# Attention phase: step order written out per engine, and the output-projection accumulation split over VectorE, ScalarE and GpSimd

A Trainium2 kernel in raw Bass, reviewed for correctness before it was run.

## The reference

~~~python
import numpy as np
import jax
import jax.numpy as jnp
def _softmax(x, axis=-1):
    return jax.nn.softmax(x, axis=axis)
def _gelu(x):
    return jax.nn.gelu(x, approximate=True)
def _silu(x):
    return jax.nn.silu(x)
def _sigmoid(x):
    return jax.nn.sigmoid(x)
def _layernorm(x, axis=-1, eps=1e-05):
    m = jnp.mean(x, axis=axis, keepdims=True)
    v = jnp.var(x, axis=axis, keepdims=True)
    return (x - m) / jnp.sqrt(v + eps)
def _scatter_add(tgt, idx, src, axis=0):
    return tgt.at[idx].add(src)
def _segment_sum(src, seg, n):
    return jax.ops.segment_sum(src, seg, n)
kernel_name = 'mk_early_fusion_d1_tok_img768_r4_c3cc66'
def setup_inputs(seed: int=0):
    np.random.seed(seed)
    _w = jnp.asarray
    def _rec_inputs():
        import jax
        import jax.numpy as jnp
        _rk = jax.random.key(seed)
        x = 1.64766e-05 + 1.00005 * jax.random.normal(jax.random.fold_in(_rk, 1), (8, 3, 512, 192), jnp.float32)
        txt = -0.000331106 + 0.408041 * jax.random.normal(jax.random.fold_in(_rk, 2), (8, 32, 192), jnp.float32)
        return (x, txt)
    x, txt = _rec_inputs()
    def _L0_tok_setup():
        import jax, jax.numpy as jnp
        import numpy as np
        NUM_BANDS = 6
        D_MODEL = 192
        B, N = (2, 512)
        IN_FEATURES = 3 * NUM_BANDS * 2 * D_MODEL
        key = jax.random.key(seed)
        k_xyz, k_w = jax.random.split(key)
        xyz = jax.random.normal(k_xyz, (B, 3, N, D_MODEL), dtype=jnp.float32)
        freq_bands = 2.0 ** jnp.linspace(0.0, NUM_BANDS - 1, NUM_BANDS).astype(jnp.float32)
        bound = 1.0 / np.sqrt(IN_FEATURES)
        W = jax.random.uniform(k_w, (D_MODEL, IN_FEATURES), dtype=jnp.float32, minval=-bound, maxval=bound)
        return {'xyz': xyz, 'freq_bands': freq_bands, 'W': W}
    _L0_tok_all = _L0_tok_setup()
    _L0_tok_in = {k: v for k, v in _L0_tok_all.items() if k in ('freq_bands', 'W')}
    del _L0_tok_all
    def _L0_attn_setup():
        import jax, jax.numpy as jnp
        import numpy as np
        INIT_STD = 0.05
        key = jax.random.key(seed)
        k1, k2, k3 = jax.random.split(key, 3)
        b, p, d = (2, 512, 192)
        h, n = (12, 64)
        x = jax.random.normal(k1, (b, p, d), dtype=jnp.float32)
        w_qkv = INIT_STD * jax.random.normal(k2, (h, 3, d, n), dtype=jnp.float32)
        w_o = INIT_STD * jax.random.normal(k3, (h * n, d), dtype=jnp.float32)
        return {'x': x, 'w_qkv': w_qkv, 'w_o': w_o}
    _L0_attn_all = _L0_attn_setup()
    _L0_attn_in = {k: v for k, v in _L0_attn_all.items() if k in ('w_qkv', 'w_o')}
    del _L0_attn_all
    def _L0_ffn_setup():
        import jax, jax.numpy as jnp
        import numpy as np
        key = jax.random.key(seed)
        ks = jax.random.split(key, 6)
        B, N, D, E, S, H = (4, 1024, 192, 4, 256, 768)
        sc = lambda d: 1.0 / np.sqrt(d)
        return {'x': jax.random.normal(ks[0], (B, N, D), dtype=jnp.float32), 'phi': jax.random.normal(ks[1], (E, S, D), dtype=jnp.float32) * sc(D), 'w1': jax.random.normal(ks[2], (E, D, H), dtype=jnp.float32) * sc(D), 'b1': jnp.zeros((E, H), dtype=jnp.float32), 'w2': jax.random.normal(ks[3], (E, H, D), dtype=jnp.float32) * sc(H), 'b2': jnp.zeros((E, D), dtype=jnp.float32)}
    _L0_ffn_all = _L0_ffn_setup()
    _L0_ffn_in = {k: v for k, v in _L0_ffn_all.items() if k in ('phi', 'w1', 'b1', 'w2', 'b2')}
    del _L0_ffn_all
    return {'x': x, 'txt': txt, 'L0_tok_freq_bands': _L0_tok_in['freq_bands'], 'L0_tok_W': _L0_tok_in['W'], 'L0_attn_w_qkv': _L0_attn_in['w_qkv'], 'L0_attn_w_o': _L0_attn_in['w_o'], 'L0_ffn_phi': _L0_ffn_in['phi'], 'L0_ffn_w1': _L0_ffn_in['w1'], 'L0_ffn_b1': _L0_ffn_in['b1'], 'L0_ffn_w2': _L0_ffn_in['w2'], 'L0_ffn_b2': _L0_ffn_in['b2']}
def reference(x, txt, L0_tok_freq_bands, L0_tok_W, L0_attn_w_qkv, L0_attn_w_o, L0_ffn_phi, L0_ffn_w1, L0_ffn_b1, L0_ffn_w2, L0_ffn_b2):
    import jax
    import jax.numpy as jnp
    def _L0_tok_ref(xyz, freq_bands, W):
        import jax, jax.numpy as jnp
        import numpy as np
        NUM_BANDS = 6
        D_MODEL = 192
        B, N = (2, 512)
        IN_FEATURES = 3 * NUM_BANDS * 2 * D_MODEL
        b, c, n, d = xyz.shape
        xb = 2.0 * jnp.pi * xyz[..., None] * freq_bands
        feat = jnp.concatenate([jnp.sin(xb), jnp.cos(xb)], axis=-1)
        feat = feat.reshape(b, n, -1)
        return jnp.einsum('bnf,of->bno', feat, W)
    def _L0_attn_ref(x, w_qkv, w_o):
        import jax, jax.numpy as jnp
        import numpy as np
        INIT_STD = 0.05
        head_dim = w_qkv.shape[-1]
        qkv = jnp.einsum('bpv,havn->bhapn', x, w_qkv)
        q, k, v = (qkv[:, :, 0], qkv[:, :, 1], qkv[:, :, 2])
        scale = jnp.sqrt(jnp.asarray(head_dim, dtype=x.dtype))
        scores = jnp.einsum('bhqn,bhkn->bhqk', q, k) / scale
        attn = jax.nn.softmax(scores, axis=-1)
        out = jnp.einsum('bhqk,bhkn->bhqn', attn, v)
        b, h, p, n = out.shape
        out = out.transpose(0, 2, 1, 3).reshape(b, p, h * n)
        return jnp.einsum('bpi,ij->bpj', out, w_o)
    def _L0_ffn_ref(x, phi, w1, b1, w2, b2):
        import jax, jax.numpy as jnp
        import numpy as np
        logits = jnp.einsum('bnd,esd->bnes', x, phi)
        B, N, E, S = logits.shape
        dispatch = jax.nn.softmax(logits, axis=1)
        combine = jax.nn.softmax(logits.reshape(B, N, E * S), axis=-1).reshape(B, N, E, S)
        slots = jnp.einsum('bnd,bnes->besd', x, dispatch)
        h = jax.nn.gelu(jnp.einsum('besd,edh->besh', slots, w1) + b1[None, :, None, :])
        y = jnp.einsum('besh,ehd->besd', h, w2) + b2[None, :, None, :]
        out = jnp.einsum('besd,bnes->bnd', y, combine)
        return out
    h = _L0_tok_ref(x, L0_tok_freq_bands, L0_tok_W)
    h = jnp.concatenate([h, txt], axis=1)
    h = h + _L0_attn_ref(_layernorm(h, axis=-1), L0_attn_w_qkv, L0_attn_w_o)
    h = h + _L0_ffn_ref(_layernorm(h, axis=-1), L0_ffn_phi, L0_ffn_w1, L0_ffn_b1, L0_ffn_w2, L0_ffn_b2)
    return h
_drawn_inputs = setup_inputs
def setup_inputs(seed=0):
    import zlib
    import numpy as np
    out = dict(_drawn_inputs(seed))
    spreads = {'L0_ffn_b1': (0.0, 0.1), 'L0_ffn_b2': (0.0, 0.1)}
    factors = {'L0_ffn_phi': 4.714}
    for name, (base, spread) in spreads.items():
        noise = np.random.default_rng([zlib.crc32(name.encode()), seed]).standard_normal(out[name].shape)
        drawn = base * np.exp(spread * noise) if base else spread * noise
        out[name] = jnp.asarray(drawn.astype(out[name].dtype))
    for name, factor in factors.items():
        out[name] = (out[name] * factor).astype(out[name].dtype)
    return out
~~~

## The kernel before

This version passed the check below.

Parts that the change does not touch are left out, as marked.

~~~python
from contextlib import ExitStack
import concourse.bass as bass
from concourse import mybir
F32 = mybir.dt.float32
F32R = mybir.dt.float32r
ACT = mybir.ActivationFunctionType
ALU = mybir.AluOpType
AXX = mybir.AxisListType.X
AXXY = mybir.AxisListType.XY
P = 128
NB, NX, NT, D = 8, 512, 32, 192
N = NX + NT
TQ = [128, 128, 128, 128, 32]
NTILE = len(TQ)
HALF = N // 2
D1 = D - P
BANDS = 6
CH = 5
NKU = (CH - 1) * 2 * BANDS + BANDS
EPS = 1e-5
MAGIC = 12582912.0
TWO_PI = 6.2831845
HALF_PI = 1.5707963
NH, HD = 12, 64
NP = NH // 2
NE, NS, FH = 4, 256, 768
ES = NE * NS
NM = ES // P
FM = FH // P
class Tally:
    def __init__(self, sem, per):
        self.sem, self.per = sem, per
    def start(self, eng, ahead=0):
        if self.per > ahead:
            eng.sem_inc(self.sem, self.per - ahead)
    def wait(self, eng, it, k):
        eng.wait_ge(self.sem, it * self.per + (self.per + k))
def tok_phase(nc, sem, h, aps):
    x_d, w_d, f_d, txt_d = aps
    NU = CH * 3
    SLOTS = 3
# ... lines 42 to 44 left out
    with ExitStack() as ctx:
        def sb(name, shape, dt=F32):
            return ctx.enter_context(nc.sbuf_tensor(name, shape, dt))
# ... lines 48 to 56 left out
        acc = [ctx.enter_context(nc.psum_tensor(f"tok_acc{t}", [P, 512], F32)) for t in range(4)]
# ... lines 58 to 73 left out
        def _(sp):
# ... lines 75 to 82 left out
            with sp.Fori(0, NB - 1) as b:
                for c in range(CH):
                    src = x_d[bass.ds(b + 1, 1), c].rearrange("o p n -> (o p) n")
                    x_used.wait(sp, b, c + 1)
                    sp.dma_start(x[:, c, :], src).then_inc(x_in[c].sem, 16)
            sp.wait_ge(w_in, 16)
            sp.wait_ge(txt_in, 16)
        @block.vector
        def _(dve):
# ... lines 92 to 99 left out
            with dve.Fori(0, NB) as b:
                for u in range(NU):
# ... lines 102 to 105 left out
                    for jj in range(2):
                        j = 2 * jp + jj
                        dve.tensor_scalar(shifted[:, jj, :], x[:, c, :], freq[:, j:j + 1], MAGIC,
                                          ALU.mult, ALU.add).then_inc(shifted_ok.sem, 1)
                    shifted_ok.wait(dve, b, 2 * u + 2)
                    dve.tensor_scalar(whole[:, :, :], shifted[:, :, :], MAGIC, None,
# ... lines 112 to 121 left out
                    if c < CH - 1:
                        dve.scalar_tensor_tensor(absturn[:, s, :, :], turn[:, s, :, :], -1.0, turn[:, s, :, :],
                                                 ALU.mult, ALU.max).then_inc(abs_ok.sem, 1)
                    else:
                        dve.scalar_tensor_tensor(turn[D1:P, s, :, :], turn[D1:P, s, :, :], -1.0,
# ... lines 127 to 131 left out
        def _(act):
# ... lines 133 to 135 left out
            with act.Fori(0, NB) as b:
                for u in range(NU):
                    c, s = u // 3, u % SLOTS
                    feat_used.wait(act, b, u - SLOTS + 1)
                    if c < CH - 1:
                        turn_ok.wait(act, b, 2 * u + 2)
                        act.activation(feat[:, s, 0, :, :], turn[:, s, :, :], ACT.Sin,
                                       scale=TWO_PI).then_inc(feat_ok.sem, 1)
                        abs_ok.wait(act, b, u + 1)
                        act.activation(feat[:, s, 1, :, :], absturn[:, s, :, :], ACT.Sin, bias=sc[:, 2:3],
                                       scale=-TWO_PI).then_inc(feat_ok.sem, 1)
                    else:
                        abs_ok.wait(act, b, u + 1)
                        act.activation(feat[:, s, 0, :, :], turn[:, s, :, :], ACT.Sin, bias=sc[:, 1:2],
                                       scale=sc[:, 0:1]).then_inc(feat_ok.sem, 1)
                for t in range(4):
                    if t < 3:
# ... lines 153 to 155 left out
                    act.activation(h[:, bass.ds(b * NTILE + t, 1), :].rearrange("p o d -> p (o d)"),
                                   acc[t][:, 0:D], ACT.Copy).then_inc(acc_out.sem, 1)
        @block.tensor
        def _(pe):
# ... lines 160 to 162 left out
            with pe.Fori(0, NB) as b:
                k = 0
                for u in range(NU):
# ... lines 166 to 177 left out
                    last.then_inc(feat_used.sem, 1)
def rows_of(h, batch, t, c0=0, c1=D):
    rows = h[0:TQ[t], bass.ds(batch * NTILE + t, 1), c0:c1]
    return rows.rearrange("p o d -> p (o d)")
class LayerNorm:
# ... lines 183 to 193 left out
    def sums(self, dve, batch, t):
        dve.bn_stats(self.stats[0:TQ[t], t, :], rows_of(self.h, batch, t)).then_inc(self.stats_ok.sem, 1)
    def moments(self, dve, it, t):
        self.stats_ok.wait(dve, it, t + 1)
        take_wait(dve, self.taken)
        dve.bn_aggr(self.mv[0:TQ[t], t, :], self.stats[0:TQ[t], t, :]).then_inc(self.mv_ok.sem, 1)
    def scale(self, pool, it):
        self.mv_ok.wait(pool, it, NTILE)
        take_wait(pool, self.taken)
        pool.tensor_scalar(self.rstd[:, 0, :], self.mv[:, :, 1], EPS, None, ALU.add).then_inc(self.rstd_ok.sem, 1)
        self.rstd_ok.wait(pool, it, 1)
        pool.tensor_tensor(self.rstd[:, 1, :], self.rstd[:, 0, :], self.rstd[:, 2, :],
                           ALU.pow).then_inc(self.rstd_ok.sem, 1)
# ... lines 207 to 209 left out
            last = dve.tensor_scalar(self.hn[0:TQ[t], t, o:o + c1 - c0], rows_of(self.h, batch, t, c0, c1),
                                     self.mv[0:TQ[t], t, 0:1], self.rstd[0:TQ[t], 1, t:t + 1],
                                     ALU.subtract, ALU.mult)
        last.then_inc(self.hn_ok.sem, 1)
    def whole(self, dve, it, batch):
        for t in range(NTILE):
            self.sums(dve, batch, t)
        for t in range(NTILE):
            self.moments(dve, it, t)
        for t in range(NTILE):
            self.apply(dve, it, batch, t)
def ahead(it):
    return isinstance(it, int)
def take_wait(eng, taken):
    eng.sem_inc(taken, 1)
def attn_order():
    steps = []
    for n in range(NH + 2):
        old, older = 0 <= n - 1 < NH, 0 <= n - 2 < NH
        for i in range(NTILE):
            if i == 1 and older:
                steps.append(("PV", n - 2, 4))
            if n < NH:
                steps.append(("S", n, i))
            if n == 0:
                steps.append(("V", i))
            if old:
                steps += [("T", n - 1, u) for u in {0: [], 1: [0, 1], 2: [2], 3: [3], 4: [4, 5]}[i]]
            if i == 0 and older:
                steps += [("PV", n - 2, 2), ("PV", n - 2, 3)]
            if i >= 3 and old:
                steps.append(("PV", n - 1, i - 3))
            if i == (0 if n % 2 else 2) and n // 2 + 1 < NP:
                steps.append(("QK", n // 2 + 1, n % 2))
            if i in (2, 3) and n == 10:
                steps.append(("TR", i - 2))
            if i in (2, 3) and n == 11:
                steps.append(("QK", 0, i - 2))
            if i == 3 and older:
                steps.append(("Y", n - 2))
            if n in (6, 7, 8):
                steps.append((("LS", "LM", "LA")[n - 6], i))
    return steps
def swapped(steps, first, second):
    out, at = [], None
    for s in steps:
        if s[0] == first and at is not None:
            out.insert(at, s)
            at += 1
        else:
            out.append(s)
            at = len(out) - 1 if s[0] == second else None
    return out
def attn_phase(nc, sem, h, aps):
    w0_d, w1_d, wo_d = aps
    W3 = 3 * NH * HD
    steps = attn_order()
    slot_of = {s: i for i, s in enumerate(x for x in steps if x[0] in ("TR", "QK", "S", "Y"))}
    bank_of = {s: i for i, s in enumerate(x for x in steps if x[0] in ("T", "Y"))}
    slot_users = list(slot_of)
    act_steps = swapped(steps, "T", "S")
    PRO = [("TR", 0), ("TR", 1), ("QK", 0, 0), ("QK", 0, 1)]
    qk_index = {s: i for i, s in enumerate(x for x in steps if x[0] == "QK")}
    NSLOT, NBANK = len(slot_of), len(bank_of)
    with ExitStack() as ctx:
        def sb(name, shape, dt=F32):
            return ctx.enter_context(nc.sbuf_tensor(name, shape, dt))
        def ps(name, shape):
            return ctx.enter_context(nc.psum_tensor(name, shape, F32))
        ident = sb("at_ident", [P, P])
        hn = sb("at_hn", [P, NTILE, 2 * P])
        stats = sb("at_stats", [P, NTILE, 6])
        mv = sb("at_mv", [P, NTILE, 2])
        rstd = sb("at_rstd", [P, 3, NTILE])
        x0h, x0l, x1s = (sb(n, [P, N], F32R) for n in ("at_x0h", "at_x0l", "at_x1s"))
        w0h, w0l, w1h = (sb(n, [P, W3], F32R) for n in ("at_w0h", "at_w0l", "at_w1h"))
        w1l = sb("at_w1l", [D1, W3], F32R)
        woh, wol = (sb(n, [P, NH, D], F32R) for n in ("at_woh", "at_wol"))
        qk_h = sb("at_qk_h", [P, 2, N], F32R)
        q_l = sb("at_q_l", [P, N], F32R)
        k_l = sb("at_k_l", [P, 2, N], F32R)
        q_s = sb("at_q_s", [P, 2, 2, N], F32R)
        k_s = sb("at_k_s", [P, 2, 2, N], F32R)
        v_s = sb("at_v_s", [P, NTILE, NH, 2 * HD], F32R)
        prob = sb("at_prob", [P, 2, NTILE, N])
        pt_h, pt_l = (sb(n, [P, NTILE, N], F32R) for n in ("at_pt_h", "at_pt_l"))
        o_h, o_l = (sb(n, [P, N], F32R) for n in ("at_o_h", "at_o_l"))
        negmax, rowsum, rinv = (sb(n, [P, NH, NTILE]) for n in ("at_negmax", "at_rowsum", "at_rinv"))
        slots = [ps(f"at_slot{i}", [P, 2, 512]) for i in range(2)]
        banks = [ps(f"at_bank{i}", [P, 512]) for i in range(2)]
        o_ps = ps("at_o", [P, 2, 512])
        stage = prob[:, :, :, :].rearrange("p a t n -> p (a t n)")
        w_in = [sem(f"at_w_in{i}") for i in range(3)]
        ident_ok = sem("at_ident_ok")
        w_hi, w_lo, w_sent = sem("at_w_hi"), sem("at_w_lo"), sem("at_const")
        ln = LayerNorm(sem, "at_ln", h, hn, stats, mv, rstd)
        slot_full = Tally(sem("at_slot_full"), NSLOT)
        bank_full = Tally(sem("at_bank_full"), NBANK)
        o_full = Tally(sem("at_o_full"), NH)
        v_full = Tally(sem("at_v_full"), NTILE)
        tr_h, tr_l = Tally(sem("at_tr_h"), 2), Tally(sem("at_tr_l"), 2)
        v_h, v_l = Tally(sem("at_v_h"), NTILE), Tally(sem("at_v_l"), NTILE)
        proj_h, proj_l = Tally(sem("at_proj_h"), NH), Tally(sem("at_proj_l"), NH)
        stacked = [Tally(sem(f"at_stacked{i}"), NP // 2 * 128) for i in range(2)]
        max_ok = Tally(sem("at_max_ok"), NH * NTILE)
        exp_ok = Tally(sem("at_exp_ok"), NH * NTILE)
        ptr_h, ptr_l = Tally(sem("at_ptr_h"), NH * 6), Tally(sem("at_ptr_l"), NH * 6)
        out_h, out_l = Tally(sem("at_out_h"), NH), Tally(sem("at_out_l"), NH)
        rinv_ok = Tally(sem("at_rinv_ok"), NH)
        added = Tally(sem("at_added"), 2 * NH)
        taken = sem("at_taken")
        pro_full = sem("at_pro_full")
        block = ctx.enter_context(nc.Block())
        def stack_count(p):
            return (p + 1) // 2 * 128
        def pair_before(p):
            return (p - 1) % NP
        def full_wait(eng, it, step):
            if ahead(it):
                eng.wait_ge(pro_full, PRO.index(step) + 1)
            else:
                slot_full.wait(eng, it, slot_of[step] + 1)
        def transposed(dst, k, i):
            bank = banks[k % 2]
            if i == 0:
# ... lines 335 to 337 left out
            return [(dst[0:kw, i - 1, 0:NX], bank[0:kw, :])]
        def slot_view(k, tq, width):
            return slots[k % 2][0:tq, :, 0:width]
        def v_halves(t):
            return [o_ps[:, a, :] for a in range(2)] if t % 2 == 0 else [banks[a][:, :] for a in range(2)]
        def wait_slot_free(eng, b, k):
            for back in range(1, NSLOT + 1):
                if (k - back) % NSLOT % 2 == k % 2:
                    break
            unit = slot_users[(k - back) % NSLOT]
            kind = unit[0]
            tally, count = {
                "TR": lambda: (tr_l, unit[1] + 1),
                "QK": lambda: (proj_l, qk_index[unit] + 1),
                "S": lambda: (exp_ok, unit[1] * NTILE + unit[2] + 1),
                "Y": lambda: (added, 2 * unit[1] + 1),
            }[kind]()
            tally.wait(eng, b, count - (tally.per if k < back else 0))
        def wait_bank_free(eng, b, k):
            prev = (k - 2) % NBANK
            unit = list(bank_of)[prev]
            if unit[0] == "T":
                ptr_l.wait(eng, b, unit[1] * 6 + unit[2] + 1 - (ptr_l.per if k < 2 else 0))
            else:
                added.wait(eng, b, 2 * unit[1] + 2 - (added.per if k < 2 else 0))
        @block.sync
        def _(sp):
            stacked[0].start(sp, 128)
            stacked[1].start(sp)
            sp.dma_start(stage[:, 0:W3], w0_d).then_inc(w_in[0], 16)
            sp.dma_start(stage[:, W3:2 * W3], w1_d).then_inc(w_in[1], 16)
            sp.wait_ge(w_lo, 2)
            sp.dma_start(stage[:, 0:NH * D], wo_d).then_inc(w_in[2], 16)
            def stack(it, p):
                s = stacked[p % 2].sem
                a, z = slice(0, HD), slice(HD, P)
                proj_l.wait(sp, it, qk_index[("QK", p, 0)] + 1)
                for dst, src in ((q_s[a, p % 2, 0], qk_h[a, 0]), (q_s[z, p % 2, 0], q_l[a]),
                                 (q_s[z, p % 2, 1], qk_h[z, 0]), (q_s[a, p % 2, 1], q_l[z])):
                    sp.dma_start(dst.bitcast(F32), src.bitcast(F32)).then_inc(s, 16)
                proj_h.wait(sp, it, qk_index[("QK", p, 1)] + 1)
                for dst, src in ((k_s[a, p % 2, 0], qk_h[a, 1]), (k_s[z, p % 2, 0], qk_h[a, 1]),
                                 (k_s[z, p % 2, 1], qk_h[z, 1]), (k_s[a, p % 2, 1], qk_h[z, 1])):
                    sp.dma_start(dst.bitcast(F32), src.bitcast(F32)).then_inc(s, 16)
            stack(-1, 0)
            with sp.Fori(0, NB) as b:
                for p in [*range(1, NP), 0]:
                    stack(b, p)
            sp.wait_ge(stacked[0].sem, (NB + 1) * stacked[0].per)
        @block.gpsimd
        def _(pool):
            ln.rstd_ok.start(pool, 2)
            pool.memset(ident[:, :], 0.0).then_inc(ident_ok, 1)
            pool.memset(rstd[:, :, :], -0.5).then_inc(ident_ok, 1)
            pool.memset(mv[:, :, :], 1.0).then_inc(ident_ok, 1)
            pool.memset(rowsum[:, :, :], 1.0).then_inc(ident_ok, 1)
            pool.wait_ge(ident_ok, 4)
            pool.affine_select(out=ident[:, :], in_=ident[:, :], compare_op=ALU.not_equal, fill=1.0, base=0,
                               pattern=[[-1, P]], channel_multiplier=1).then_inc(ident_ok, 1)
            ln.scale(pool, -1)
            with pool.Fori(0, NB) as b:
                ln.scale(pool, b)
        @block.scalar
        def _(act):
            for s in (v_h, exp_ok, ptr_h, out_h):
                s.start(act)
            tr_h.start(act, 2)
            proj_h.start(act, 2)
            act.wait_ge(w_in[0], 16)
            act.activation(w0h[:, :], stage[:, 0:W3], ACT.Copy).then_inc(w_hi, 1)
            act.wait_ge(w_in[1], 16)
            act.activation(w1h[:, :], stage[:, W3:2 * W3], ACT.Copy).then_inc(w_hi, 1)
            act.wait_ge(w_in[2], 16)
            act.activation(woh[:, :, :].rearrange("p h d -> p (h d)"), stage[:, 0:NH * D],
                           ACT.Copy).then_inc(w_hi, 1)
            act.wait_ge(ident_ok, 5)
            act.wait_ge(w_lo, 3)
            def run(order, b):
                for step in order:
                    kind = step[0]
                    if kind == "TR":
                        full_wait(act, b, step)
                        src = slots[slot_of[step] % 2][:, :, :].rearrange("p a n -> p (a n)")[:, 0:N]
                        act.activation((x1s if step[1] else x0h)[:, :], src, ACT.Copy).then_inc(tr_h.sem, 1)
                    elif kind == "V":
                        t = step[1]
                        v_full.wait(act, b, t + 1)
                        for a in range(2):
                            src = v_halves(t)[a][0:TQ[t], 0:6 * HD].rearrange("p (h n) -> p h n", n=HD)
                            last = act.activation(v_s[0:TQ[t], t, 6 * a:6 * a + 6, 0:HD], src, ACT.Copy)
                        last.then_inc(v_h.sem, 1)
                    elif kind == "QK":
                        p, m = step[1:]
                        full_wait(act, b, step)
                        if not ahead(b):
                            stacked[pair_before(p) % 2].wait(act, b, stack_count(pair_before(p)))
                        act.activation(qk_h[:, m, :].rearrange("p (a n) -> p a n", a=2), slot_view(slot_of[step], P, HALF),
                                       ACT.Copy, scale=(0.125 if m == 0 else 1.0)).then_inc(proj_h.sem, 1)
                    elif kind == "S":
                        n, i = step[1:]
                        tq = TQ[i]
                        max_ok.wait(act, b, n * NTILE + i + 1)
                        act.activation(prob[0:tq, n % 2, i, :].rearrange("p (a n) -> p a n", a=2),
                                       slot_view(slot_of[step], tq, HALF), ACT.Exp, bias=negmax[0:tq, n, i:i + 1],
                                       accum_out=rowsum[0:tq, n, i:i + 1]).then_inc(exp_ok.sem, 1)
                    elif kind == "T":
                        n, i = step[1:]
                        bank_full.wait(act, b, bank_of[step] + 1)
                        for dst, src in transposed(pt_h, bank_of[step], i):
                            last = act.activation(dst, src, ACT.Copy)
                        last.then_inc(ptr_h.sem, 1)
                    elif kind == "PV" and step[2] == NTILE - 1:
                        o_full.wait(act, b, step[1] + 1)
                        act.activation(o_h[:, :].rearrange("p (a n) -> p a n", a=2), o_ps[:, :, 0:HALF],
                                       ACT.Copy).then_inc(out_h.sem, 1)
            run([s for s in PRO], -1)
            with act.Fori(0, NB) as b:
                run(act_steps, b)
        @block.vector
        def _(dve):
            for s in (v_l, max_ok, ptr_l, out_l, rinv_ok, added):
                s.start(dve)
            ln.start(dve, True)
            tr_l.start(dve, 2)
            proj_l.start(dve, 2)
            dve.wait_ge(w_hi, 1)
            dve.tensor_tensor(w0l[:, :], stage[:, 0:W3], w0h[:, :].bitcast(F32), ALU.subtract).then_inc(w_lo, 1)
            dve.wait_ge(w_hi, 2)
            dve.tensor_tensor(w1l[:, :], stage[0:D1, W3:2 * W3], w1h[0:D1, :].bitcast(F32),
                              ALU.subtract).then_inc(w_lo, 1)
            dve.wait_ge(w_hi, 3)
# ... lines 469 to 472 left out
            def run(order, b):
                for step in order:
# ... lines 475 to 493 left out
                    elif kind == "V":
                        t = step[1]
                        v_h.wait(dve, b, t + 1)
                        for a in range(2):
                            src = v_halves(t)[a][0:TQ[t], 0:6 * HD].rearrange("p (h n) -> p h n", n=HD)
# ... lines 499 to 502 left out
                    elif kind == "QK":
# ... lines 504 to 506 left out
                        dve.scalar_tensor_tensor(low, slot_view(slot_of[step], P, HALF), (1.0 if m else 0.125),
                                                 qk_h[:, m, :].rearrange("p (a n) -> p a n", a=2).bitcast(F32),
                                                 ALU.mult, ALU.subtract).then_inc(proj_l.sem, 1)
                    elif kind == "S":
                        n, i = step[1:]
                        tq = TQ[i]
                        full_wait(dve, b, step)
                        dve.tensor_reduce(negmax[0:tq, n, i:i + 1], slot_view(slot_of[step], tq, HALF), AXXY,
                                          ALU.max, negate=True).then_inc(max_ok.sem, 1)
                    elif kind == "T":
                        n, i = step[1:]
                        ptr_h.wait(dve, b, n * 6 + i + 1)
                        for (dst, src), (high, _) in zip(transposed(pt_l, bank_of[step], i),
                                                         transposed(pt_h, bank_of[step], i)):
                            last = dve.tensor_tensor(dst, src, high.bitcast(F32), ALU.subtract)
                        last.then_inc(ptr_l.sem, 1)
                        if i == 0:
                            exp_ok.wait(dve, b, (n + 1) * NTILE)
                            dve.reciprocal(rinv[:, n, :], rowsum[:, n, :]).then_inc(rinv_ok.sem, 1)
                    elif kind == "PV" and step[2] == NTILE - 1:
                        out_h.wait(dve, b, step[1] + 1)
                        dve.tensor_tensor(o_l[:, :].rearrange("p (a n) -> p a n", a=2), o_ps[:, :, 0:HALF],
                                          o_h[:, :].rearrange("p (a n) -> p a n", a=2).bitcast(F32),
                                          ALU.subtract).then_inc(out_l.sem, 1)
                    elif kind == "Y":
                        n = step[1]
                        rinv_ok.wait(dve, b, n + 1)
                        added.wait(dve, b, 2 * n)
                        full_wait(dve, b, step)
                        for t, tq in enumerate(TQ):
                            if t < 4:
                                src = slots[slot_of[step] % 2][0:tq, t // 2, (t % 2) * D:(t % 2 + 1) * D]
                            else:
                                bank_full.wait(dve, b, bank_of[step] + 1)
                                src = banks[bank_of[step] % 2][0:tq, 0:D]
                            row = rows_of(h, b, t)
                            last = dve.scalar_tensor_tensor(row, src, rinv[0:tq, n, t:t + 1], row, ALU.mult, ALU.add)
                            if t >= 3:
                                last.then_inc(added.sem, 1)
            ln.whole(dve, -1, 0)
            run(PRO, -1)
            with dve.Fori(0, NB) as b:
                run(steps, b)
        @block.tensor
        def _(pe):
            for s in (slot_full, bank_full, o_full, v_full):
                s.start(pe)
            pe.wait_ge(w_lo, 3)
            pe.wait_ge(ident_ok, 5)
            def run(order, b):
                for step in order:
                    kind = step[0]
                    done = slot_full.sem if not ahead(b) else pro_full
                    if step in slot_of:
                        slot = slots[slot_of[step] % 2]
                        if not ahead(b):
                            wait_slot_free(pe, b, slot_of[step])
                        elif PRO.index(step) == 1:
                            tr_l.wait(pe, b, 1)
                        elif PRO.index(step) == 3:
                            proj_l.wait(pe, b, qk_index[step])
                    if kind == "TR":
                        m = step[1]
                        ln.hn_ok.wait(pe, b, NTILE)
                        take_wait(pe, taken)
                        flat = slot[:, :, :].rearrange("p a n -> p (a n)")
                        for t, tq in enumerate(TQ):
                            last = pe.transpose(flat[:, t * P:t * P + tq], hn[0:tq, t, m * P:(m + 1) * P],
                                                ident[0:tq, 0:tq])
                        last.then_inc(done, 1)
                    elif kind == "V":
                        t = step[1]
                        if t == 0:
                            tr_l.wait(pe, b, 0)
                            out_l.wait(pe, b, 0)
                        elif t == 1:
                            ptr_l.wait(pe, b, 0)
                            added.wait(pe, b, 0)
                        else:
                            v_l.wait(pe, b, t - 1)
                        rows = slice(t * P, t * P + TQ[t])
                        for a in range(2):
                            cols = slice(2 * NH * HD + a * 6 * HD, 2 * NH * HD + (a + 1) * 6 * HD)
                            terms = [(x0h[:, rows], w0h[:, cols]), (x0l[:, rows], w0h[:, cols]),
                                     (x0h[:, rows], w0l[:, cols]), (x1s[:, rows], w1h[:, cols]),
                                     (x1s[0:D1, rows], w1l[:, cols])]
                            for j, (lhs, rhs) in enumerate(terms):
                                last = pe.matmul(v_halves(t)[a][0:TQ[t], 0:6 * HD], lhs, rhs,
                                                 start=(j == 0), stop=(j == 4))
                        last.then_inc(v_full.sem, 1)
                    elif kind == "QK":
                        p, m = step[1:]
                        if p == 0:
# ... lines 600 to 623 left out
                    elif kind == "T":
# ... lines 625 to 627 left out
                        if k == 0:
                            v_l.wait(pe, b, NTILE)
                        exp_ok.wait(pe, b, (n + 1) * NTILE)
                        take_wait(pe, taken)
                        bank = banks[k % 2]
                        if i == 0:
# ... lines 634 to 636 left out
                        else:
                            kw = TQ[i - 1]
                            for t in range(4):
                                last = pe.transpose(bank[0:kw, t * P:(t + 1) * P],
                                                    prob[:, n % 2, t, (i - 1) * P:(i - 1) * P + kw], ident[:, :])
                        last.then_inc(bank_full.sem, 1)
                    elif kind == "PV":
                        n, t = step[1:]
# ... lines 645 to 657 left out
                    elif kind == "Y":
                        n = step[1]
                        out_l.wait(pe, b, n + 1)
                        for t, tq in enumerate(TQ):
                            if t < 4:
                                dst = slot[0:tq, t // 2, (t % 2) * D:(t % 2 + 1) * D]
                            else:
                                wait_bank_free(pe, b, bank_of[step])
                                dst = banks[bank_of[step] % 2][0:tq, 0:D]
                            rows = slice(t * P, t * P + tq)
                            for j, (lhs, rhs) in enumerate(((o_h, woh), (o_l, woh), (o_h, wol))):
                                last = pe.matmul(dst, lhs[:, rows], rhs[:, n, :], start=(j == 0), stop=(j == 2))
                            if t == 3:
                                last.then_inc(done, 1)
                        last.then_inc(bank_full.sem, 1)
            run(PRO, -1)
            with pe.Fori(0, NB) as b:
# ... lines 675 to 682 left out
def ffn_phase(nc, sem, h, aps):
    phi0_d, phi1_d, w1a_d, w1b_d, b1_d, w2_d, b2_d, out_d = aps
    order = ffn_order()
    NU = len(order)
# ... lines 687 to 695 left out
    with ExitStack() as ctx:
        def sb(name, shape, dt=F32):
            return ctx.enter_context(nc.sbuf_tensor(name, shape, dt))
# ... lines 699 to 718 left out
        slots = [ctx.enter_context(nc.psum_tensor(f"ff_slot{i}", [P, 1024], F32)) for i in range(4)]
# ... lines 720 to 747 left out
        def inverse(dve, b, m):
            disp_exp.wait(dve, b, m + 1)
            dve.reciprocal(rd[:, m:m + 1], sumd[:, m:m + 1]).then_inc(rd_ok.sem, 1)
        def normalise(eng, b, m):
            rd_ok.wait(eng, b, m + 1)
            take_wait(eng, ln.taken if m % 2 else taken)
            eng.tensor_scalar(disp[:, m, :], disp[:, m, :], rd[:, m:m + 1], None,
                              ALU.mult).then_inc((odd_ok if m % 2 else even_ok).sem, 1)
        def released(u):
            return {
# ... lines 758 to 767 left out
        def slot(u):
            return slots[place[u]]
        def full_wait(eng, it, u):
            if ahead(it):
                eng.wait_ge(pro_full, u[1] + 1)
            else:
                full.wait(eng, it, at[u] + 1)
        def slot_free(pe, b, u):
            if ahead(b):
# ... lines 777 to 784 left out
            tally, count = released(unit)
            tally.wait(pe, b, count - (tally.per if k < back else 0))
        def parts_of(e, m):
            ms, ss = slice(m * P, (m + 1) * P), slice(e * NS, (e + 1) * NS)
# ... lines 789 to 791 left out
        def _(sp):
# ... lines 793 to 800 left out
            with sp.Fori(0, NB) as b:
# ... lines 802 to 805 left out
                fin_ok.wait(sp, b, NTILE)
                take_wait(sp, taken)
                sp.dma_start(main, rows).then_inc(sent.sem, 16)
                sp.dma_start(tail, last).then_inc(sent.sem, 16)
            sp.wait_ge(sent.sem, (NB + 1) * 32)
        @block.gpsimd
        def _(pool):
            ln.rstd_ok.start(pool, 2)
            pool.memset(ident[:, :], 0.0).then_inc(const_ok, 1)
            pool.memset(rstd[:, :, :], -0.5).then_inc(const_ok, 1)
            pool.memset(mv[:, :, :], 1.0).then_inc(const_ok, 1)
            pool.memset(sumc[:, :], 1.0).then_inc(const_ok, 1)
            pool.wait_ge(const_ok, 4)
            pool.affine_select(out=ident[:, :], in_=ident[:, :], compare_op=ALU.not_equal, fill=1.0, base=0,
                               pattern=[[-1, P]], channel_multiplier=1).then_inc(const_ok, 1)
# ... lines 821 to 827 left out
        def _(act):
# ... lines 829 to 831 left out
            act.wait_ge(phi_in, 32)
            act.activation(phi0h[:, :], stage_phi0, ACT.Copy).then_inc(w_hi, 1)
            act.activation(phi1s[:, :], stage_phi1, ACT.Copy).then_inc(w_hi, 1)
            act.wait_ge(w1_in, 32)
            act.activation(w0h[:, :, :].rearrange("p e m -> p (e m)"), stage_w0, ACT.Copy).then_inc(w_hi, 1)
            act.activation(w1s[:, :, :].rearrange("p e m -> p (e m)"), stage_w1, ACT.Copy).then_inc(w_hi, 1)
            def high(b, u):
                full_wait(act, b, u)
                act.activation((x1h if u[1] else x0h)[:, :], slot(u)[:, 0:N], ACT.Copy).then_inc(tr_h.sem, 1)
            high(-1, ("TR", 0))
            high(-1, ("TR", 1))
            act.wait_ge(w_lo, 4)
            act.wait_ge(b_in, 32)
            with act.Fori(0, NB) as b:
                for u in order:
# ... lines 847 to 849 left out
                    elif kind == "L":
                        t, tq = u[1], TQ[u[1]]
                        maxc.wait(act, b, t + 1)
                        act.activation(logit[0:tq, t, :], slot(u)[0:tq, :], ACT.Copy).then_inc(logit_out.sem, 1)
                        act.activation(comb[0:tq, t, :], slot(u)[0:tq, :], ACT.Exp, bias=nmc[0:tq, t:t + 1],
                                       accum_out=sumc[0:tq, t:t + 1]).then_inc(comb_ok.sem, 1)
# ... lines 856 to 860 left out
                    elif kind == "DT":
                        t, tq = u[1], TQ[u[1]]
                        full.wait(act, b, at[u] + 1)
                        act.activation(logit[0:tq, t, :], slot(u)[0:tq, :], ACT.Copy).then_inc(dt_out.sem, 1)
                    elif kind == "SL":
                        full.wait(act, b, at[u] + 1)
                        act.activation((s1h if u[1] else s0h)[:, :], slot(u)[:, :], ACT.Copy).then_inc(sl_h.sem, 1)
                    elif kind == "H":
                        e, part = u[1:]
                        full.wait(act, b, at[u] + 1)
                        ms = range(4) if part == 0 else range(4, FM)
                        for m in ms:
# ... lines 873 to 876 left out
        def _(dve):
# ... lines 878 to 902 left out
            with dve.Fori(0, NB) as b:
                following = (b + 1) % NB
                for u in order:
# ... lines 906 to 908 left out
                    elif kind == "L":
                        t, tq = u[1], TQ[u[1]]
                        full.wait(dve, b, at[u] + 1)
                        dve.tensor_reduce(nmc[0:tq, t:t + 1], slot(u)[0:tq, :], AXX, ALU.max,
                                          negate=True).then_inc(maxc.sem, 1)
# ... lines 914 to 1064 left out
def early_fusion_kernel(nc, x_d, txt_d, f_d, wtok_d, w0_d, w1_d, wo_d,
                        phi0_d, phi1_d, w1a_d, w1b_d, b1_d, w2_d, b2_d, out_d):
    with ExitStack() as ctx:
        def sem(name):
            return ctx.enter_context(nc.semaphore(name))
        h = ctx.enter_context(nc.sbuf_tensor("h", [P, NB * NTILE, D], F32))
# ... lines 1071 to 1098 left out
def kernel(x, txt, L0_tok_freq_bands, L0_tok_W, L0_attn_w_qkv, L0_attn_w_o, L0_ffn_phi, L0_ffn_w1,
# ... lines 1100 to 1107 left out
    for name, a in laid_out(*given).items():
        arrays[f"in_{name}_dram"] = a
        args.append(nc.dram_tensor(f"in_{name}_dram", a.shape, mybir.dt.from_np(a.dtype), kind="ExternalInput").ap())
    args.append(nc.dram_tensor("out_0_dram", (NB, N, D), F32, kind="ExternalOutput").ap())
# ... lines 1112 to 1115 left out
~~~

## The change

The attention phase replaces its generated step list with one token table per engine, so that TensorE, ScalarE and VectorE each follow their own order within a head's stage. The last PV step of the older head moves behind the first two probability transposes on all three engines, so those transposes and their copies need not queue behind it. The residual update of `Y` is divided: VectorE adds query tiles 0 and 1 straight from PSUM, while ScalarE scales tiles 2 to 4 into a double-buffered `scaled` tile and GpSimd adds them into `h`. The aim is to take load off VectorE and shorten stalls between engines.

~~~diff
--- before.py
+++ after.py
@@ -221,54 +221,51 @@
 def ahead(it):
     return isinstance(it, int)
 def take_wait(eng, taken):
     eng.sem_inc(taken, 1)
-def attn_order():
+ATTN_STAGES = {
+    "tensor": ("S0 p2 p3 S1 T0 T1 p4 S2 T2 Q S3 T3 P0 Y S4 T4 T5 P1",
+               "S0 p2 p3 Q S1 T0 T1 p4 S2 T2 S3 T3 P0 Y S4 T4 T5 P1"),
+    "scalar": ("S0 T0 T1 p4 S1 T2 S2 Q T3 S3 Y T4 T5 S4",
+               "S0 Q T0 T1 p4 S1 T2 S2 T3 S3 Y T4 T5 S4"),
+    "vector": ("S0 S1 T0 T1 p4 S2 T2 Q S3 T3 Y S4 T4 T5",
+               "S0 Q S1 T0 T1 p4 S2 T2 S3 T3 Y S4 T4 T5"),
+}
+def attn_order(engine):
     steps = []
     for n in range(NH + 2):
-        old, older = 0 <= n - 1 < NH, 0 <= n - 2 < NH
-        for i in range(NTILE):
-            if i == 1 and older:
-                steps.append(("PV", n - 2, 4))
-            if n < NH:
-                steps.append(("S", n, i))
-            if n == 0:
-                steps.append(("V", i))
-            if old:
-                steps += [("T", n - 1, u) for u in {0: [], 1: [0, 1], 2: [2], 3: [3], 4: [4, 5]}[i]]
-            if i == 0 and older:
-                steps += [("PV", n - 2, 2), ("PV", n - 2, 3)]
-            if i >= 3 and old:
-                steps.append(("PV", n - 1, i - 3))
-            if i == (0 if n % 2 else 2) and n // 2 + 1 < NP:
-                steps.append(("QK", n // 2 + 1, n % 2))
-            if i in (2, 3) and n == 10:
-                steps.append(("TR", i - 2))
-            if i in (2, 3) and n == 11:
-                steps.append(("QK", 0, i - 2))
-            if i == 3 and older:
-                steps.append(("Y", n - 2))
-            if n in (6, 7, 8):
-                steps.append((("LS", "LM", "LA")[n - 6], i))
+        tile = -1
+        for token in ATTN_STAGES[engine][n % 2].split():
+            name, i = token[0], int(token[1:] or 0)
+            if name == "S":
+                if tile >= 0:
+                    steps += extra_steps(n, tile)
+                tile = i
+            head = n - {"S": 0, "T": 1, "P": 1, "p": 2, "Y": 2, "Q": 0}[name]
+            if name == "Q":
+                if n // 2 + 1 < NP:
+                    steps.append(("QK", n // 2 + 1, n % 2))
+            elif 0 <= head < NH:
+                steps.append(("Y", head) if name == "Y" else ({"p": "PV", "P": "PV"}.get(name, name), head, i))
+        steps += extra_steps(n, tile)
     return steps
-def swapped(steps, first, second):
-    out, at = [], None
-    for s in steps:
-        if s[0] == first and at is not None:
-            out.insert(at, s)
-            at += 1
-        else:
-            out.append(s)
-            at = len(out) - 1 if s[0] == second else None
-    return out
+def extra_steps(n, i):
+    if n == 0:
+        return [("V", i)]
+    if n in (6, 7, 8):
+        return [(("LS", "LM", "LA")[n - 6], i)]
+    if n == 10 and i in (2, 3):
+        return [("TR", i - 2)]
+    if n == 11 and i in (2, 3):
+        return [("QK", 0, i - 2)]
+    return []
 def attn_phase(nc, sem, h, aps):
     w0_d, w1_d, wo_d = aps
     W3 = 3 * NH * HD
-    steps = attn_order()
+    steps, act_steps, dve_steps = (attn_order(engine) for engine in ("tensor", "scalar", "vector"))
     slot_of = {s: i for i, s in enumerate(x for x in steps if x[0] in ("TR", "QK", "S", "Y"))}
     bank_of = {s: i for i, s in enumerate(x for x in steps if x[0] in ("T", "Y"))}
     slot_users = list(slot_of)
-    act_steps = swapped(steps, "T", "S")
     PRO = [("TR", 0), ("TR", 1), ("QK", 0, 0), ("QK", 0, 1)]
     qk_index = {s: i for i, s in enumerate(x for x in steps if x[0] == "QK")}
     NSLOT, NBANK = len(slot_of), len(bank_of)
     with ExitStack() as ctx:
@@ -294,8 +291,9 @@
         prob = sb("at_prob", [P, 2, NTILE, N])
         pt_h, pt_l = (sb(n, [P, NTILE, N], F32R) for n in ("at_pt_h", "at_pt_l"))
         o_h, o_l = (sb(n, [P, N], F32R) for n in ("at_o_h", "at_o_l"))
         negmax, rowsum, rinv = (sb(n, [P, NH, NTILE]) for n in ("at_negmax", "at_rowsum", "at_rinv"))
+        scaled = sb("at_scaled", [P, 2, NTILE - 2, D])
         slots = [ps(f"at_slot{i}", [P, 2, 512]) for i in range(2)]
         banks = [ps(f"at_bank{i}", [P, 512]) for i in range(2)]
         o_ps = ps("at_o", [P, 2, 512])
         stage = prob[:, :, :, :].rearrange("p a t n -> p (a t n)")
@@ -315,9 +313,10 @@
         exp_ok = Tally(sem("at_exp_ok"), NH * NTILE)
         ptr_h, ptr_l = Tally(sem("at_ptr_h"), NH * 6), Tally(sem("at_ptr_l"), NH * 6)
         out_h, out_l = Tally(sem("at_out_h"), NH), Tally(sem("at_out_l"), NH)
         rinv_ok = Tally(sem("at_rinv_ok"), NH)
-        added = Tally(sem("at_added"), 2 * NH)
+        added, scaled_ok, pool_added = Tally(sem("at_added"), NH), Tally(sem("at_scaled_ok"), 2 * NH), Tally(
+            sem("at_pool_added"), 3 * NH)
         taken = sem("at_taken")
         pro_full = sem("at_pro_full")
         block = ctx.enter_context(nc.Block())
         def stack_count(p):
@@ -349,18 +348,20 @@
             tally, count = {
                 "TR": lambda: (tr_l, unit[1] + 1),
                 "QK": lambda: (proj_l, qk_index[unit] + 1),
                 "S": lambda: (exp_ok, unit[1] * NTILE + unit[2] + 1),
-                "Y": lambda: (added, 2 * unit[1] + 1),
+                "Y": lambda: (added, unit[1] + 1),
             }[kind]()
+            if kind == "Y":
+                scaled_ok.wait(eng, b, 2 * unit[1] + 1 - (scaled_ok.per if k < back else 0))
             tally.wait(eng, b, count - (tally.per if k < back else 0))
         def wait_bank_free(eng, b, k):
             prev = (k - 2) % NBANK
             unit = list(bank_of)[prev]
             if unit[0] == "T":
                 ptr_l.wait(eng, b, unit[1] * 6 + unit[2] + 1 - (ptr_l.per if k < 2 else 0))
             else:
-                added.wait(eng, b, 2 * unit[1] + 2 - (added.per if k < 2 else 0))
+                scaled_ok.wait(eng, b, 2 * unit[1] + 2 - (scaled_ok.per if k < 2 else 0))
         @block.sync
         def _(sp):
             stacked[0].start(sp, 128)
             stacked[1].start(sp)
@@ -394,13 +395,24 @@
             pool.wait_ge(ident_ok, 4)
             pool.affine_select(out=ident[:, :], in_=ident[:, :], compare_op=ALU.not_equal, fill=1.0, base=0,
                                pattern=[[-1, P]], channel_multiplier=1).then_inc(ident_ok, 1)
             ln.scale(pool, -1)
+            pool_added.start(pool)
             with pool.Fori(0, NB) as b:
-                ln.scale(pool, b)
+                for n in range(NH):
+                    if n == 6:
+                        ln.scale(pool, b)
+                    for t in range(2, NTILE):
+                        pool_added.wait(pool, b, 3 * (n - 1) + t - 1)
+                        if t != 3:
+                            scaled_ok.wait(pool, b, 2 * n + 1 + t // 4)
+                        take_wait(pool, ln.taken)
+                        row = rows_of(h, b, t)
+                        pool.tensor_tensor(row, scaled[0:TQ[t], n % 2, t - 2, :], row,
+                                           ALU.add).then_inc(pool_added.sem, 1)
         @block.scalar
         def _(act):
-            for s in (v_h, exp_ok, ptr_h, out_h):
+            for s in (v_h, exp_ok, ptr_h, out_h, scaled_ok):
                 s.start(act)
             tr_h.start(act, 2)
             proj_h.start(act, 2)
             act.wait_ge(w_in[0], 16)
@@ -449,8 +461,25 @@
                     elif kind == "PV" and step[2] == NTILE - 1:
                         o_full.wait(act, b, step[1] + 1)
                         act.activation(o_h[:, :].rearrange("p (a n) -> p a n", a=2), o_ps[:, :, 0:HALF],
                                        ACT.Copy).then_inc(out_h.sem, 1)
+                    elif kind == "Y":
+                        n = step[1]
+                        rinv_ok.wait(act, b, n + 1)
+                        pool_added.wait(act, b, 3 * (n - 1))
+                        for t in range(2, NTILE):
+                            if t == 2:
+                                full_wait(act, b, step)
+                                src = slots[slot_of[step] % 2][0:TQ[t], 1, 0:D]
+                            elif t == 3:
+                                src = slots[slot_of[step] % 2][0:TQ[t], 1, D:2 * D]
+                            else:
+                                bank_full.wait(act, b, bank_of[step] + 1)
+                                src = banks[bank_of[step] % 2][0:TQ[t], 0:D]
+                            last = act.activation(scaled[0:TQ[t], n % 2, t - 2, :], src, ACT.Copy,
+                                                  scale=rinv[0:TQ[t], n, t:t + 1])
+                            if t >= 3:
+                                last.then_inc(scaled_ok.sem, 1)
             run([s for s in PRO], -1)
             with act.Fori(0, NB) as b:
                 run(act_steps, b)
         @block.vector
@@ -530,24 +559,19 @@
                                           ALU.subtract).then_inc(out_l.sem, 1)
                     elif kind == "Y":
                         n = step[1]
                         rinv_ok.wait(dve, b, n + 1)
-                        added.wait(dve, b, 2 * n)
+                        added.wait(dve, b, n)
                         full_wait(dve, b, step)
-                        for t, tq in enumerate(TQ):
-                            if t < 4:
-                                src = slots[slot_of[step] % 2][0:tq, t // 2, (t % 2) * D:(t % 2 + 1) * D]
-                            else:
-                                bank_full.wait(dve, b, bank_of[step] + 1)
-                                src = banks[bank_of[step] % 2][0:tq, 0:D]
+                        for t in range(2):
                             row = rows_of(h, b, t)
-                            last = dve.scalar_tensor_tensor(row, src, rinv[0:tq, n, t:t + 1], row, ALU.mult, ALU.add)
-                            if t >= 3:
-                                last.then_inc(added.sem, 1)
+                            last = dve.scalar_tensor_tensor(row, slots[slot_of[step] % 2][:, 0, t * D:(t + 1) * D],
+                                                            rinv[:, n, t:t + 1], row, ALU.mult, ALU.add)
+                        last.then_inc(added.sem, 1)
             ln.whole(dve, -1, 0)
             run(PRO, -1)
             with dve.Fori(0, NB) as b:
-                run(steps, b)
+                run(dve_steps, b)
         @block.tensor
         def _(pe):
             for s in (slot_full, bank_full, o_full, v_full):
                 s.start(pe)
@@ -580,9 +604,9 @@
                             tr_l.wait(pe, b, 0)
                             out_l.wait(pe, b, 0)
                         elif t == 1:
                             ptr_l.wait(pe, b, 0)
-                            added.wait(pe, b, 0)
+                            scaled_ok.wait(pe, b, 0)
                         else:
                             v_l.wait(pe, b, t - 1)
                         rows = slice(t * P, t * P + TQ[t])
                         for a in range(2):
~~~

## The check

The check is the build for the chip, then a run in the instruction-level simulator with its race detector on. The run must end, and the outputs must be finite and agree with the reference within bounds. The ways it can end:

A. it passes
B. a data race: two accesses to the same memory (SBUF, PSUM or DRAM) that nothing orders, a PSUM bank conflict among them
C. a semaphore race: a wait that different increments can meet, or an increment or clear that is not ordered with a wait and can change what the wait sees
D. deadlock or hang: instructions wait on each other for ever, whether the build finds the cycle, the simulator stops, or the run times out
E. NaN or inf turns up in an output or on the way
F. wrong values: finite, but they differ from the reference by more than the check allows
G. a read of memory that was never written or still holds another tile's data, or an access out of bounds
H. the build refuses the kernel: no space, an operand or instruction that the hardware rules do not allow, or a check of the builder such as low-precision accumulation
I. the chip stops the program with an error

## The review, before the run

**New Y path**
- `scaled[:, n % 2]`: ScalarE waits `pool_added.wait(act, b, 3 * (n - 1))`, so heads up to n-2 have been added before it rewrites that half. At b=0, n=0 the value is 33, and `pool_added.start` supplies 36. Safe.
- GpSimd waits for 2n+1 (tiles 2 and 3) and 2n+2 (tile 4). ScalarE increments after t=3 and t=4, and t=2 is covered by ScalarE order. Safe.
- Repeated read-modify-write of one `h` row: `3 * (n - 1) + t - 1` is exactly the previous head's add of the same tile. Safe.
- Slot release needs `added` n+1 and `scaled_ok` 2n+1; bank release needs 2n+2. V1 waits for all 24 of the previous trip. VectorE reads bank 0 of the slot and ScalarE bank 1, so they do not collide.
- `ln.scale` at n==6 sits after head 5's adds (ScalarE stage 7). It needs LM from stage 7 and feeds LA in stage 8. No cycle.
- In the last trip, any LayerNorm read of an earlier batch's rows follows GpSimd's adds through `pool_added`, ScalarE and VectorE.

**Space**
- `scaled` adds 4608 bytes per partition. The visible attention tensors plus `h` then total about 210,600 bytes. The Trainium skill's SBUF page gives about 208 KiB usable (212,992), so it is tight but fits.

**Deadlock**
- At n=10, ScalarE runs `S3 Y T4 T5 TR1 S4` and TensorE runs `S3 T3 P0 Y TR1 S4 T4 T5`. TR1 needs S3's exp, S4 needs Y's release, T4 needs T3's `ptr_l`, and T5 needs `scaled_ok`. All of these come earlier on their engines.
- At n=11, ScalarE takes T3 before QK(0,0). TensorE reaches T3 without QK(0,0) being consumed, because S3 uses the slot S2 left. No cycle.
- The empty heads of stages 12 and 13 are filtered. NSLOT=86 and NBANK=84, both even.

**Least trusted: `p4` moved behind `T0 T1`**
- `pt_h` and `pt_l` are `[P, NTILE, N]`, with one buffer for all heads. ScalarE's T step waits only on `bank_full.wait(act, b, bank_of[step] + 1)`. VectorE's T step waits only on `ptr_h` before it writes `pt_l`. Neither waits for PV to have finished reading.
- The old protection was TensorE order. Stage n ran `p2 p3 p4 S1 T0 T1`, so the `bank_full` of T(n-1,0) implied that every PV(n-2,·) was done.
- Transpose units 1 to 5 write `dst[0:kw, i - 1, 0:NX]`, which is 512 query columns of one key tile. Columns 512:544 of all five key tiles must therefore come from unit 0, whose body is not shown. With six units per head there is no other place for them.
- So T0 writes `pt_h[0:32, 4, 512:544]`, and PV(n-2,4) must read those bytes as key tile 4.
- The new TensorE order is `S0 p2 p3 S1 T0 T1 p4`. T0 raises `bank_full` while T1 and PV(n-2,4) are still to run.
- ScalarE's order is `S0 T0 T1 p4`, so its own `o_full` wait also comes after the write. VectorE's `S0 S1 T0 T1 p4` exposes `pt_l` the same way.
- The first instance is stage 2 of trip 0: ScalarE writes head 1's tail while TensorE's PV(0,4) reads head 0's.
- No visible semaphore orders that read before the write. A wait by PV on `ptr_l` would cover only its own head's transposes. If the write lands first, the last 32 queries use the next head's probabilities for 32 keys.
- Tiles 0 to 3 are safe, because `p2 p3` still precede T0 and PV 0 and 1 ran a stage earlier.

**Numerics and operands**
- Copy with a per-partition scale followed by a GpSimd fp32 add matches the old fused form to rounding. GpSimd touches only SBUF.

Chances: A 7%, B 84%, C 1%, D 2%, E 0.5%, F 3%, G 0.5%, H 1.5%, I 0.5%.

Forecast: B

## The result

The version failed with a data race.

~~~text
RaceCondition: Single-core race (core 0)
WRITE(at_pt_h) without proper synchronization with prior op READ(at_pt_h) which is PE instruction #1929, but this WRITE is only synchronized with PE instructions through #1922.
Prior Instruction I-3603 :  PE Matmult out=[dt.float32@at_o_set+512:[[1024, 128], [1, 272]]] in=[dt.float32r@at_pt_h_set+2448:[[2720, 32], [1, 272]], dt.float32r@at_v_s_set+6144:[[7680, 32], [1, 128]]] start_tensor_calc=False stop_tensor_calc=False tile_size=(32, 128) tile_position=(0, 0) 
Current Instruction I-1526 : ACT Activation out=[dt.float32r@at_pt_h_set+2688:[[2720, 32], [1, 32]]] in=[dt.float32@at_bank0_set+128:[[512, 32], [1, 32]], 0, 1, 0] func=ActivationFunctionType.Copy  update:S[at_ptr_h]++1
~~~

## The repair

A later version passed the same check. Against the failing version:

~~~diff
--- before.py
+++ after.py
@@ -217,46 +217,46 @@
         for t in range(NTILE):
             self.moments(dve, it, t)
         for t in range(NTILE):
             self.apply(dve, it, batch, t)
 def ahead(it):
     return isinstance(it, int)
 def take_wait(eng, taken):
     eng.sem_inc(taken, 1)
 ATTN_STAGES = {
-    "tensor": ("S0 p2 p3 S1 T0 T1 p4 S2 T2 Q S3 T3 P0 Y S4 T4 T5 P1",
-               "S0 p2 p3 Q S1 T0 T1 p4 S2 T2 S3 T3 P0 Y S4 T4 T5 P1"),
-    "scalar": ("S0 T0 T1 p4 S1 T2 S2 Q T3 S3 Y T4 T5 S4",
-               "S0 Q T0 T1 p4 S1 T2 S2 T3 S3 Y T4 T5 S4"),
-    "vector": ("S0 S1 T0 T1 p4 S2 T2 Q S3 T3 Y S4 T4 T5",
-               "S0 Q S1 T0 T1 p4 S2 T2 S3 T3 Y S4 T4 T5"),
+    "tensor": ("S0 p2 p3 p4 S1 T0 T1 S2 T2 Q S3 T3 P0 Y S4 T4 T5 P1",
+               "S0 p2 p3 Q p4 S1 T0 T1 S2 T2 S3 T3 P0 Y S4 T4 T5 P1"),
+    "scalar": ("S0 p4 T0 T1 S1 T2 S2 Q T3 S3 Y T4 T5 S4",
+               "S0 Q p4 T0 T1 S1 T2 S2 T3 S3 Y T4 T5 S4"),
+    "vector": ("S0 p4 S1 T0 T1 S2 T2 Q S3 T3 Y S4 T4 T5",
+               "S0 Q p4 S1 T0 T1 S2 T2 S3 T3 Y S4 T4 T5"),
 }
 def attn_order(engine):
     steps = []
     for n in range(NH + 2):
         tile = -1
         for token in ATTN_STAGES[engine][n % 2].split():
             name, i = token[0], int(token[1:] or 0)
             if name == "S":
                 if tile >= 0:
                     steps += extra_steps(n, tile)
                 tile = i
             head = n - {"S": 0, "T": 1, "P": 1, "p": 2, "Y": 2, "Q": 0}[name]
             if name == "Q":
                 if n // 2 + 1 < NP:
                     steps.append(("QK", n // 2 + 1, n % 2))
             elif 0 <= head < NH:
                 steps.append(("Y", head) if name == "Y" else ({"p": "PV", "P": "PV"}.get(name, name), head, i))
+            if name == "S" and n == 0:
+                steps.append(("V", i))
         steps += extra_steps(n, tile)
     return steps
 def extra_steps(n, i):
-    if n == 0:
-        return [("V", i)]
     if n in (6, 7, 8):
         return [(("LS", "LM", "LA")[n - 6], i)]
     if n == 10 and i in (2, 3):
         return [("TR", i - 2)]
     if n == 11 and i in (2, 3):
         return [("QK", 0, i - 2)]
     return []
 def attn_phase(nc, sem, h, aps):
     w0_d, w1_d, wo_d = aps
~~~

## Which parts matter

Each of these was run through the same check:

- only the part of the repair at lines 226 to 231 (from `"tensor": ("S0 p2 p3 S1 T0 T1 p4 S2 T2 Q S3 T3 P0 Y S4 T4 T5 P1",`) of the failing version: passed the check
- only the part of the repair at lines 252 to 253 (from `if n == 0:`) of the failing version: deadlocked ("DeadlockException: Deadlock detected! / simulate(): machine quiescent with 9 timeline(s) still parked — deadlock: /   core 0 I-1092: parked on SemWait { wait: SyncWait { sync_type: semaphore, id: 150, ant_name: Some("at_scaled_ok"), wait_mode: sem_ge_reg, wait_value: None, wait_reg: Some("Pool_tmp_1089") }, receive_overhead_ns: 8 }")

## Why

**The fault.** The step table for TensorE placed PV(n-2,4) behind the first transposes of the next head: `"tensor": ("S0 p2 p3 S1 T0 T1 p4 S2 T2 Q S3 T3 P0 Y S4 T4 T5 P1",`, and likewise in the second row. `pt_h` and `pt_l` are `[P, NTILE, N]`, one copy shared by all heads. ScalarE's `T` step waits only on `bank_full.wait(act, b, bank_of[step] + 1)`, which TensorE raises at the end of that transpose unit. In the earlier version TensorE ran `p4` before `T0`, so this count also proved that the older head's last PV had finished. The new order removed that proof, and no wait replaced it. ScalarE's own `o_full` wait, in its `p4` step, also came after `T0`.

**The message, in numbers.** A row of `pt_h` holds 5 × 544 = 2720 elements.

- The write starts at 2688 = 4 × 544 + 512. This is key tile 4, queries 512 to 543, on 32 partitions. Units other than 0 write columns `0:NX`, so this is unit 0. Its source is bank 0, column 128 = 4 × 32.
- The read starts at 2448 = 4 × 544 + 272. This is key tile 4, queries 272 to 543, so it contains the written bytes.
- A row of `v_s` holds 5 × 12 × 128 = 7680 elements, and 6144 = 4 × 12 × 128 is tile 4, head 0. The reader is therefore PV(0,4), in stage 2.
- In stage 2, T(1,0) has bank index 6, after head 0's six transposes, and so uses bank 0. This agrees with the message.

The write is ordered with TensorE only through #1922. If that is the last transpose of T(1,0), T1's four transposes are #1923 to #1926 and PV(0,4) begins at #1927. That fits a read at #1929, but the PV body is left out, so this count is an inference.

**What the repair does.** The part at lines 226 to 231 passed alone, so the table is the cure. With `p4` before `S1 T0` on TensorE, the count for T(n-1,0) again implies that PV(n-2,4) has read its operands. VectorE's write of `pt_l` follows through `ptr_h`. This restores a real ordering and does not merely quiet the detector.

The same part also moves ScalarE's `p4` ahead of `T0`, so its `o_full` wait now precedes the write too. Whether the tensor rows or the scalar rows alone would be enough was not run.

**What has nothing to do with it.** Emitting `("V", i)` directly after the stage-0 `S` puts V2 back in front of QK(1,0). The race does not depend on that, since the table part passed with `V` still in `extra_steps`.

Removing `if n == 0:` and its return alone deletes every `V` step, and that run deadlocked. In code order:

1. GpSimd's first wait on `scaled_ok` in a trip is for head 0. ScalarE raises it in Y(0), in stage 2.
2. Before that, in stage 1, ScalarE must pass T(0,0), which waits for `bank_full`.
3. TensorE stands in T(0,0) at `v_l.wait(pe, b, NTILE)`. With no `V` step, `v_l` keeps its starting 5 and never reaches the 10 needed in trip 0.

The message prints only a GpSimd wait on `at_scaled_ok`. The rest is read from the code.

**Not settled.** The loop trip of the reported pair is not shown. Nor is it shown whether the detector would also have reported `pt_l`, since it stopped at the first race.

## On a chip

It could do harm: the Trainium skill's architecture overview says the engines run in parallel and synchronise only through semaphores, and the code has none for this pair. If ScalarE's copy landed before PV(n-2,4) read its operand, the last 32 queries of that head would use the high part of the next head's probabilities for 32 keys, with no error raised. The message lists the read as the prior operation, so the reported run shows a missing order and not a wrong value.

## The review in hindsight

The review was right, in the letter and in the place. The deciding step was to ask what had protected `pt_h` before the change: "The old protection was TensorE order." From there it compared `p4 S1 T0 T1` with `S1 T0 T1 p4` and checked that neither ScalarE's nor VectorE's `T` step waits for PV.

The body of transpose unit 0 is left out. The review derived its destination by elimination: units 1 to 5 write only columns `0:NX`, so `pt_h[0:32, 4, 512:544]` must come from unit 0. The tool's offset 2688 is exactly that slice. It also named PV(0,4) as the first victim, and the `v_s` offset 6144 confirms head 0, tile 4. Its "trip 0" follows from the code, but the message does not print it.

Its clearance of the new `scaled` path and of the slot and bank counts is consistent with the runs: the table part passed with that code unchanged.

## What to carry to other kernels

When an engine's program order is rearranged, list each single-copy buffer and ask which semaphore count proved its last reader done. A count raised on completion of a TensorE matmul or transpose also vouches for the matmuls before it, which complete in program order (DMAs that an engine has issued carry no such promise), and moving a step behind it silently withdraws that proof. Check every slice the early steps write: here T0 and T1 came early; T1 writes key tile 0, whose PV was already done, while T0, which writes a 32-column tail, reached bytes still being read. When moving steps from one generator to another, apply the removal and the insertion together, because the removal alone deadlocked here.
